# A change to a kernel

A Trainium2 kernel in Tile for eight cores. Each change is traced through the code before it is run; then its result is given, and at the end why.

## The inputs

From the reference program:

~~~python
kernel_name = 'mk_cond_seq_d2_seqx_r4_c2bbf0'
~~~

The reference program's inputs, by name, type and shape, before any split over the cores:

~~~text
x: bfloat16 [4, 512, 256]
cond_256: bfloat16 [4, 64]
L0_cond_Wd: bfloat16 [128, 256]
L0_cond_bd: bfloat16 [128]
L0_cond_Wu: bfloat16 [256, 128]
L0_cond_bu: bfloat16 [256]
L0_cond_Wdd: bfloat16 [32768, 64]
L0_cond_bdd: bfloat16 [32768]
L0_cond_Wdu: bfloat16 [32768, 64]
L0_cond_bdu: bfloat16 [32768]
L1_cond_attn_gamma_w: bfloat16 [256, 64]
L1_cond_attn_beta_w: bfloat16 [256, 64]
L1_cond_W_q: bfloat16 [256, 256]
L1_cond_W_k: bfloat16 [256, 256]
L1_cond_W_v: bfloat16 [256, 256]
L1_cond_W_o: bfloat16 [256, 256]
L1_cond_attn_alpha_w: bfloat16 [256, 64]
L1_cond_ffn_gamma_w: bfloat16 [256, 64]
L1_cond_ffn_beta_w: bfloat16 [256, 64]
L1_cond_gate_w: bfloat16 [1024, 256]
L1_cond_hidden_w: bfloat16 [1024, 256]
L1_cond_out_w: bfloat16 [256, 1024]
L1_cond_out_b: bfloat16 [256]
L1_cond_ffn_alpha_w: bfloat16 [256, 64]
~~~

## The kernel

This version passes the check below.

~~~python
from contextlib import ExitStack
import concourse.bass as bass
from concourse import mybir
AF = mybir.ActivationFunctionType
ALU = mybir.AluOpType
AX = mybir.AxisListType
F32 = mybir.dt.float32
FR = mybir.dt.float32r
BF = mybir.dt.bfloat16
ALL8 = ("core_a", "core_b", "hbm")
P = 128
def input_shard_spec():
    return {
        "x": (("core_a", "core_b"), None, None),
        "L0_cond_Wdd": (ALL8, None),
        "L0_cond_Wdu": (ALL8, None),
        "L0_cond_bdd": (ALL8,),
        "L0_cond_bdu": (ALL8,),
        "L0_cond_Wd": (ALL8, None),
        "L0_cond_Wu": (ALL8, None),
    }
def kernel(tc, ins, outs):
    nc = tc.nc
    with ExitStack() as ctx:
        ctx.enter_context(nc.allow_low_precision(reason="bf16 operands, fp32 accumulation"))
        ctx.enter_context(nc.allow_non_contiguous_dma(reason="small strided loads"))
        sb = ctx.enter_context(tc.sbuf_pool(name="sb", bufs=1))
        ps = ctx.enter_context(tc.psum_pool(name="ps", bufs=1))
        def S2(shape, dt, name):
            return ps.tile(shape, dt, name=name, tag="st", bufs=2)
        def B1(shape, dt, name):
            return ps.tile(shape, dt, name=name, tag="x", bufs=3)
        oa = ps.tile([P, 512], F32, name="oa")
        rcvd = sb.tile([P, 8, 32], BF, name="rcvd")
        rcvu = sb.tile([P, 8, 32], BF, name="rcvu")
        ev = [sb.tile([P, 8, 256], BF, name=f"ev{t}") for t in range(2)]
        ctx.enter_context(tc.manual_schedule())
        V, A, T, G, SP = nc.vector, nc.scalar, nc.tensor, nc.gpsimd, nc.sync
        mm = T.matmul
        nc.scalar.preload_act_table_set("natural_log_exp_and_others")
        wdd = [sb.tile([P, 16, 64], BF, name=f"wdd{c}") for c in range(2)]
        wdu = [sb.tile([P, 16, 64], BF, name=f"wdu{c}") for c in range(2)]
        sdd = ins["L0_cond_Wdd"].rearrange("(p j) h -> p j h", j=32)
        sdu = ins["L0_cond_Wdu"].rearrange("(p j) h -> p j h", j=32)
        for c in range(2):
            SP.dma_start(out=wdd[c][:], in_=sdd[:, 16 * c:16 * c + 16, :])
        cond = ins["cond_256"]
        hb = sb.tile([8, P], BF, name="hb")
        V.memset(hb[:], 0.0)
        warm = sb.tile([P, P], BF, name="warm")
        V.memset(warm[:], 1.0)
        ident = sb.tile([P, P], BF, name="ident")
        V.memset(ident[:], 1.0)
        G.affine_select(ident[:], ident[:], pattern=[[-1, P]], compare_op=ALU.is_equal, fill=0.0, base=0, channel_multiplier=1)
        wd = sb.tile([16, 256], BF, name="wd")
        bdd = sb.tile([16, 256], BF, name="bdd")
        wu = sb.tile([32, P], BF, name="wu")
        bdu = sb.tile([32, P], BF, name="bdu")
        A.dma_start(out=wd[:], in_=ins["L0_cond_Wd"][:, :])
        A.dma_start(out=bdd[:], in_=ins["L0_cond_bdd"].rearrange("(n d) -> n d", d=256))
        for c in range(2):
            SP.dma_start(out=wdu[c][:], in_=sdu[:, 16 * c:16 * c + 16, :])
        G.dma_start(out=hb[0:4, 0:64], in_=cond[:, :])
        G.dma_start(out=hb[4:8, 64:128], in_=cond[:, :])
        G.dma_start(out=wu[:], in_=ins["L0_cond_Wu"][:, :])
        G.dma_start(out=bdu[:], in_=ins["L0_cond_bdu"].rearrange("(d n) -> d n", n=P))
        pid = SP.partition_id()
        half = pid % 2
        bat = pid // 2
        xs = [sb.tile([P, 2, 256], BF, name=f"xs{i}") for i in range(2)]
        x = ins["x"]
        SP.dma_start(out=xs[0][:], in_=x[0, bass.ds(half * 256, 256), :].rearrange("(t p) d -> p t d", p=P))
        SP.dma_start(out=xs[1][:], in_=x[0, bass.ds(256 - half * 256, 256), :].rearrange("(t p) d -> p t d", p=P))
        tb = sb.tile([P, 64], BF, name="tb")
        SP.dma_start(out=tb[:], in_=cond[bass.ds(bat, 1), :].rearrange("a h -> (a h)").partition_broadcast(P))
        bd = sb.tile([P, 2], BF, name="bd")
        for dup in range(2):
            A.dma_start(out=bd[64 * dup:64 * dup + 64, :], in_=ins["L0_cond_bd"].rearrange("(n two) -> n two", two=2))
        bur = sb.tile([1, 256], BF, name="bur")
        A.dma_start(out=bur[:], in_=ins["L0_cond_bu"].rearrange("(a d) -> a d", a=1))
        adw = sb.tile([P, 6, 2, 64], BF, name="adw")
        for i, nm in enumerate(["attn_gamma_w", "attn_beta_w", "attn_alpha_w", "ffn_gamma_w", "ffn_beta_w", "ffn_alpha_w"]):
            SP.dma_start(out=adw[:, i, :, :], in_=ins["L1_cond_" + nm].rearrange("(q two) h -> q two h", two=2))
        ob = sb.tile([P, 2], BF, name="ob")
        SP.dma_start(out=ob[:], in_=ins["L1_cond_out_b"].rearrange("(q two) -> q two", two=2))
        wn = {}
        for nm in ["W_q", "W_k", "W_v"]:
            t = sb.tile([P, 2, 256], BF, name="n" + nm)
            SP.dma_start(out=t[:], in_=ins["L1_cond_" + nm].rearrange("(oh op) d -> op oh d", op=P))
            wn[nm] = t
        wo = sb.tile([P, 2, 256], BF, name="wo")
        SP.dma_start(out=wo[:], in_=ins["L1_cond_W_o"].rearrange("(q two) d -> q two d", two=2))
        gw = sb.tile([P, 8, 256], BF, name="gw")
        hw = sb.tile([P, 8, 256], BF, name="hw")
        ow = sb.tile([P, 2, 1024], BF, name="ow")
        id10 = sb.tile([32, 32], BF, name="id10")
        identf = sb.tile([P, P], FR, name="identf")
        onerow = sb.tile([1, 512], BF, name="onerow")
        ones = warm
        eps = sb.tile([P, 1], F32, name="eps")
        onecol = sb.tile([P, 4], F32, name="onecol")
        win = sb.tile([P, 1], F32, name="win")
        mean_w = sb.tile([P, P], BF, name="mean_w")
        negm = sb.tile([P, 1], F32, name="negm")
        zer = sb.tile([P, 2, 16, 16], F32, name="zer")
        wqT = sb.tile([P, 2, 16, 32], FR, name="wqT")
        wkT = sb.tile([P, 2, 16, 32], FR, name="wkT")
        vaug = sb.tile([P, 4, 16, 17], BF, name="vaug")
        blk4 = sb.tile([P, 4], BF, name="blk4")
        blk = sb.tile([P, 4, 4, 32], BF, name="blk")
        V.memset(zer[:], 0.0)
        V.memset(blk4[:], 1.0)
        G.affine_select(blk4[:], blk4[:], pattern=[[-32, 4]], compare_op=ALU.is_ge, fill=0.0, base=0, channel_multiplier=1)
        G.affine_select(blk4[:], blk4[:], pattern=[[32, 4]], compare_op=ALU.is_ge, fill=0.0, base=15, channel_multiplier=-1)
        V.tensor_scalar_mul(id10[:], ident[0:32, 0:32], 10.0)
        V.memset(onerow[:], 1.0)
        V.memset(eps[:], 1e-6)
        V.memset(blk[:], 0.0)
        V.memset(vaug[:, :, :, 16:17], 1.0)
        V.tensor_copy(identf[:], ident[:])
        V.reduce_sum(onecol[:], ident[:].rearrange("p (j i) -> p i j", i=32)[:, 16:20, :], axis=AX.X)
        V.reduce_sum(win[:], onecol[:], axis=AX.X)
        V.tensor_scalar_mul(negm[:], win[:], -1.005)
        V.tensor_scalar_mul(win[:], win[:], 300.0)
        V.memset(mean_w[:], 1.0 / 256)
        for g in range(4):
            V.tensor_copy(blk[:, g, :, 16 + g], blk4[:])
        V.tensor_copy(wqT[:, :, :, 16:32], zer[:])
        A.copy(wkT[:, :, :, 16:32], zer[:])
        def fill(n):
            for _ in range(n):
                mm(oa[:, 440:512], lhsT=warm[:], rhs=warm[:, 0:72], start=True, stop=True, skip_group_check=True)
        fill(30)
        hT = sb.tile([P, 8], BF, name="hT")
        hypd = oa[:, 0:128].rearrange("p (n r b) -> p n r b", n=16, r=2)
        wT = [sb.tile([P, P, 16], BF, name=f"wT{k}") for k in range(2)]
        def hyp_tp(k, c):
            src = (wdd, wdu)[k][c]
            for hh, cp, al in ((0, V.tensor_copy, S2), (1, A.copy, B1)):
                tp = al([P, 4, P], BF, f"tp{k}{c}{hh}")
                for i in range(4):
                    T.transpose(tp[:, i, :], src[:, 8 * hh + 2 * i:8 * hh + 2 * i + 2, :].rearrange("p a h -> p (a h)"), ident[:])
                cp(wT[k][:, :, 8 * c + 4 * hh:8 * c + 4 * hh + 4], tp[:].rearrange("p i q -> p q i"))
        def bc4(ap, k, n):
            return ap.unsqueeze(2).to_broadcast([k, n, 4])
        hyp_tp(0, 0)
        hyp_tp(0, 1)
        hps = B1([P, 8], BF, "hps")
        T.transpose(hps[:], hb[:], ident[0:8, 0:8])
        V.tensor_copy(hT[:], hps[:])
        for r in range(2):
            mm(hypd[:, :, r, :], lhsT=wd[:, r::2], rhs=bc4(id10[0:16, 0:16], 16, 16), start=(r == 0), stop=False)
            mm(hypd[:, :, r, :], lhsT=bdd[:, r::2], rhs=bc4(ident[0:16, 0:16], 16, 16), start=False, stop=False)
        hyp_tp(1, 0)
        for n in range(16):
            mm(hypd[:, n, :, :], lhsT=wT[0][:, 8 * n:8 * n + 8, :].rearrange("p a b -> p (a b)"), rhs=hT[:], start=False, stop=(n == 15))
        sndd = sb.tile([P, 4, 2, 32], BF, name="sndd")
        sndu = sb.tile([P, 4, 2, 32], BF, name="sndu")
        V.tensor_scalar_mul(
            sndd[:], hypd.rearrange("p n r b -> p b (n r)").unsqueeze(2).to_broadcast([P, 4, 2, 32]), 0.1)
        cc = ctx.enter_context(tc.collective(
            replica_groups=[list(range(8))], shared_outs=[rcvd[:], rcvu[:], ev[0][:], ev[1][:]], sems=4))
        cs = cc.sems
        inc = cc.remote_dma_broadcast_einops(rcvd[:], sndd[:].rearrange("p b e f -> p (b e) f"), remote_sem=cs[0], rearrange="R p S f -> S p R f")
        cc.wait_inc(cs[0], inc, acquire=[rcvd[:]])
        hyp_tp(1, 1)
        hypu_t = B1([P, 512], F32, "hypu")
        hypu = hypu_t[:, 0:128].rearrange("p (d n b) -> p d n b", d=16, n=2)
        for dl2 in range(2):
            for par in range(2):
                o = hypu[64 * dl2:64 * dl2 + 64, :, par, :]
                mm(o, lhsT=wu[:, par::2], rhs=bc4(id10[:, dl2::2], 32, 16), start=(par == 0), stop=False, skip_group_check=True)
                mm(o, lhsT=bdu[:, par::2], rhs=bc4(ident[0:32, dl2:32:2], 32, 16), start=False, stop=False, skip_group_check=True)
        xT = [sb.tile([P, 2, 256], BF, name=f"xT{i}") for i in range(2)]
        up = S2([P, 2, 512], F32, "up")
        def inject(r):
            for t in range(4):
                mm(up[:, r, P * t:P * t + P], lhsT=xs[t // 2][:, t % 2, r::2], rhs=ident[:], start=(t == 0), stop=True, skip_group_check=True)
        for i in range(2):
            xp = B1([P, 2, 256], BF, f"xp{i}")
            for t in range(2):
                for r in range(2):
                    T.transpose(xp[:, r, P * t:P * t + P], xs[i][:, t, r::2], ident[:])
            (V.tensor_copy, A.copy)[i](xT[i][:], xp[:])
            if i == 0:
                inject(0)
        for dl in range(16):
            mm(hypu[:, dl, :, :], lhsT=wT[1][:, 8 * dl:8 * dl + 8, :].rearrange("p a b -> p (a b)"), rhs=hT[:], start=False, stop=True, skip_group_check=True)
        V.tensor_scalar_mul(
            sndu[:], hypu.rearrange("p d n b -> p b (d n)").unsqueeze(2).to_broadcast([P, 4, 2, 32]), 0.1)
        inc = cc.remote_dma_broadcast_einops(rcvu[:], sndu[:].rearrange("p b e f -> p (b e) f"), remote_sem=cs[1], rearrange="R p S f -> S p R f")
        cc.wait_inc(cs[1], inc, acquire=[rcvu[:]])
        G.dma_start(out=gw[:], in_=ins["L1_cond_gate_w"].rearrange("(c p) d -> p c d", p=P))
        G.dma_start(out=hw[:], in_=ins["L1_cond_hidden_w"].rearrange("(c p) d -> p c d", p=P))
        G.dma_start(out=ow[:], in_=ins["L1_cond_out_w"].rearrange("(q two) d -> q two d", two=2))
        rd = rcvd[:].rearrange("p c f -> p (c f)")
        dn = [B1([P, 512], F32, f"dn{par}") for par in range(2)]
        inject(1)
        for r in range(2):
            for i in range(2):
                for par in range(2):
                    for dup in range(2):
                        mm(dn[par][64 * dup:64 * dup + 64, 256 * i:256 * i + 256], lhsT=rd[:, 2 * par + r::4], rhs=xT[i][:, r, :],
                           start=(r == 0 and i == 0), stop=True, skip_group_check=True)
        dnT = [sb.tile([P, 512], BF, name=f"dnT{par}") for par in range(2)]
        V.tensor_scalar(dnT[0][:], dn[0][:], bd[:, 0:1], 0.0, op0=ALU.add, op1=ALU.max)
        A.activation(dnT[1][:], dn[1][:], AF.Relu, bias=bd[:, 1:2])
        for r in range(2):
            mm(up[:, r, :], lhsT=bur[:, r::2], rhs=onerow[:], start=False, stop=True, skip_group_check=True)
        adm = sb.tile([P, 6, 2, 64], BF, name="adm")
        V.tensor_tensor(adm[:], adw[:], tb[:].unsqueeze(1).unsqueeze(1).to_broadcast([P, 6, 2, 64]), op=ALU.mult)
        ada = sb.tile([P, 6, 2], F32, name="ada")
        fob = sb.tile([P, 2], F32, name="fob")
        GA, BA, AA, GF, BF_, AF_ = range(6)
        V.reduce_sum(ada[:], adm[:], axis=AX.X)
        V.tensor_tensor(fob[:], ob[:], ada[:, AF_, :], op=ALU.mult)
        for r in range(2):
            V.tensor_scalar_mul(wo[:, r, :], wo[:, r, :], ada[:, AA, r:r + 1])
        gwT = [sb.tile([P, 8, P], BF, name=f"gwT{r}") for r in range(2)]
        hwT = [sb.tile([P, 8, P], BF, name=f"hwT{r}") for r in range(2)]
        owT = [sb.tile([P, 4, 2, P], BF, name=f"owT{i}") for i in range(2)]
        ru = rcvu[:].rearrange("p c f -> p (c f)")
        sq = [sb.tile([P, 512], BF, name=f"sq{r}") for r in range(2)]
        for par in range(2):
            for r in range(2):
                mm(up[:, r, :], lhsT=ru[64 * r:64 * r + 64, par::2], rhs=dnT[par][64 * r:64 * r + 64, :], start=False, stop=True, skip_group_check=True)
        for r in range(2):
            A.activation(sq[r][:], up[:, r, :], AF.Square)
        def w_tp(nm, src, cp, dst, view):
            tp = B1([P, 2, 2, P], BF, "t" + nm)
            for a in range(2):
                for b in range(2):
                    T.transpose(tp[:, a, b, :], src(a, b), ident[:])
            cp(dst, view(tp))
        wvT = sb.tile([P, 2, 256], FR, name="wvT")
        woT = sb.tile([P, 2, 2, P], BF, name="woT")
        heads = lambda tp: tp[:].rearrange("p r o (h e) -> p r (o h) e", e=16)
        w_tp("q", lambda r, oh: wn["W_q"][:, oh, r::2], A.copy, wqT[:, :, :, 0:16], heads)
        w_tp("k", lambda r, oh: wn["W_k"][:, oh, r::2], V.tensor_copy, wkT[:, :, :, 0:16], heads)
        ms = B1([P, 512], F32, "ms")
        for r in range(2):
            mm(ms[:], lhsT=mean_w[:], rhs=sq[r][:], start=(r == 0), stop=(r == 1))
        rs = sb.tile([P, 512], F32, name="rs")
        x1T = sb.tile([P, 2, 256], FR, name="x1T")
        h1 = sb.tile([P, 2, 512], F32, name="h1")
        h1b = sb.tile([P, 2, 512], FR, name="h1b")
        h1c = sb.tile([P, 2, 512], FR, name="h1c")
        hs = sb.tile([P, 2], F32, name="hs")
        hm = sb.tile([P, 2], F32, name="hm")
        kT = sb.tile([P, 4, 512], FR, name="kT")
        qT = sb.tile([P, 4, 256], FR, name="qT")
        qA = sb.tile([P, 4, 256], FR, name="qA")
        ksq = [sb.tile([P, 512], BF, name=f"ksq{g}") for g in range(4)]
        qsq = [sb.tile([P, 2, 256], BF, name=f"qsq{i}") for i in range(2)]
        R2 = sb.tile([P, 2], F32, name="R2")
        Rl = sb.tile([P, 2], F32, name="Rl")
        Kn = sb.tile([P, 2], F32, name="Kn")
        lnq = sb.tile([P, 256], F32, name="lnq")
        on = sb.tile([P, 2, 256], BF, name="on")
        ssum = sb.tile([P, 4, 2, 4], F32, name="ssum")
        rc = sb.tile([P, 4, 2, 4], F32, name="rc")
        og = oa[:, 256:392].rearrange("p (t j e) -> p t j e", t=2, j=4)
        oT = [sb.tile([P, 256], BF, name=f"oT{ih}") for ih in range(2)]
        pts = {}
        sq2 = sb.tile([P, 2, 2, P], BF, name="sq2")
        rs2 = sb.tile([P, 2, P], F32, name="rs2")
        x2b = sb.tile([P, 2, 2, P], FR, name="x2b")
        h2a = sb.tile([P, 2, 2, P], F32, name="h2a")
        h2 = [sb.tile([P, 2, P], BF, name=f"h2{t}") for t in range(2)]
        aT = [sb.tile([P, 8, P], BF, name=f"aT{t}") for t in range(2)]
        sg = [sb.tile([P, 8, P], BF, name=f"sg{t}") for t in range(2)]
        mine = [sb.tile([P, 256], BF, name=f"mine{t}") for t in range(2)]
        out = outs[0].rearrange("b l d -> (b l) d").rearrange("(R t p) d -> t p R d", t=2, p=P)
        x2 = []
        W = {}
        ops = {}
        def op(name, eng, dur, deps, fn, alloc=None, uses=(), avail=0.0):
            ops[name] = dict(eng=eng, dur=dur, deps=list(deps), fn=fn, alloc=alloc, uses=list(uses), avail=avail)
        def wk_(w, r, g):
            return w[:, r, 4 * g:4 * g + 4, :].rearrange("p a b -> p (a b)")
        def f_h1(r):
            V.scalar_tensor_tensor(h1[:, r, :], up[:, r, :], ada[:, GA, r:r + 1], rs[:], op0=ALU.mult, op1=ALU.mult, accum_out=hs[:, r:r + 1])
        def f_hm(r):
            V.tensor_scalar_mul(hm[:, r:r + 1], hs[:, r:r + 1], -1.0 / 512)
        def f_tp(key, n, mk, dt=BF, shape=None):
            W[key] = B1(shape, dt, key)
            mk(W[key])
        def f_ffn(k, i):
            tp = W[f"tf{k}{i}"] = B1([P, 8, P], BF, f"tf{k}{i}")
            if k < 2:
                for c in range(8):
                    T.transpose(tp[:, c, :], (gw, hw)[k][:, c, i::2], ident[:])
            else:
                for c in range(4):
                    for r in range(2):
                        T.transpose(tp[:, 2 * c + r, :], ow[:, r, P * (4 * i + c):P * (4 * i + c) + P], ident[:])
        def f_ffnev(k, i, cp):
            tp = W[f"tf{k}{i}"]
            if k < 2:
                cp((gwT, hwT)[k][i][:], tp[:])
            else:
                cp(owT[i][:], tp[:].rearrange("p (c r) q -> p c r q", r=2))
        def f_wt(nm):
            tp = W["tw" + nm] = B1([P, 2, 2, P], BF, "tw" + nm)
            for a in range(2):
                for b in range(2):
                    src = wo[:, b, P * a:P * a + P] if nm == "o" else wn["W_v"][:, b, a::2]
                    T.transpose(tp[:, a, b, :], src, ident[:])
        def f_kp(g):
            kp = W[f"kp{g}"] = S2([P, 1024], F32, f"kp{g}") if KPA[g] == "st" else B1([P, 512], F32, f"kp{g}")
            for r in range(2):
                mm(kp[:, 0:512], lhsT=wk_(wkT, r, g), rhs=h1c[:, r, :], start=(r == 0), stop=(r == 1))
        def f_qp(i):
            qp = W[f"qp{i}"] = B1([P, 2, 256], F32, f"qp{i}")
            for g in range(2):
                for r in range(2):
                    mm(qp[:, g, :], lhsT=wk_(wqT, r, 2 * i + g), rhs=h1b[:, r, 0:256], start=(r == 0), stop=(r == 1))
        def blk_(g):
            return blk[:, g].rearrange("p j i -> p (j i)")
        def f_qb(i):
            if i == 0:
                W["qb0"] = B1([P, 256], F32, "qb")
            for g in range(2):
                mm(W["qb0"][:], lhsT=blk_(2 * i + g), rhs=qsq[i][:, g, :], start=(i == 0 and g == 0), stop=(i == 1 and g == 1))
        def f_ksq(g):
            if KSQ[g] == "A":
                A.activation(ksq[g][:], W[f"kp{g}"][:, 0:512], AF.Square)
            else:
                G.tensor_tensor(ksq[g][:], kT[:, g, :].bitcast(F32), kT[:, g, :].bitcast(F32), op=ALU.mult)
        def f_kb(g):
            if g < 2:
                W[f"kb{g}"] = B1([P, 512], F32, f"kb{g}")
            mm(W[f"kb{min(g, 1)}"][:], lhsT=blk_(g), rhs=ksq[g][:], start=(g < 2), stop=(g in (0, 3)))
        def f_kn(i):
            A.activation(Rl[:, i:i + 1], R2[:, i:i + 1], AF.Ln, bias=eps[:])
            A.activation(Rl[:, i:i + 1], Rl[:, i:i + 1], AF.Exp, scale=0.5)
        def f_qA(a, b):
            V.scalar_tensor_tensor(qA[:, a:b, :], lnq[:].unsqueeze(1).to_broadcast([P, b - a, 256]), Kn[:, min(a, 1):min(a, 1) + 1],
                                   qT[:, a:b, :].bitcast(F32), op0=ALU.mult, op1=ALU.add)
        def f_v(t2):
            vp = W[f"vp{t2}"] = B1([P, 2, 256], F32, f"vp{t2}")
            for t in range(2):
                for r in range(2):
                    tt = 2 * t2 + t
                    mm(vp[:, t, :], lhsT=h1b[:, r, P * tt:P * tt + P], rhs=wvT[:, r, :], start=(r == 0), stop=(r == 1))
        def f_st(p, c):
            st = W[f"st{p}{c}"] = S2([P, 2, 2, 256], F32, f"st{p}{c}")
            g = p // 2
            for k2 in range(2):
                for hh in range(2):
                    j = 2 * (p % 2) + hh
                    pr = slice(32 * j, 32 * j + 32)
                    kt = 2 * c + k2
                    mm(st[:, hh, k2, :], lhsT=kT[pr, g, P * kt:P * kt + P], rhs=qA[pr, g, :], start=True, stop=True)
        def f_ex(p, c):
            pts[p, c] = sb.tile([P, 2, 2, 256], BF, name=f"pt{p}{c}", tag="pt", bufs=8)
            A.activation(pts[p, c][:], W[f"st{p}{c}"][:], AF.Exp, scale=0.25)
        def f_pv(p):
            for hh in range(2):
                h = 2 * p + hh
                for t in range(2):
                    for kt in range(4):
                        mm(og[:, t, h % 4, :], lhsT=pts[p, kt // 2][:, hh, kt % 2, P * t:P * t + P], rhs=vaug[:, kt, h, :], start=(kt == 0), stop=(kt == 3))
        def f_norm(g):
            V.tensor_scalar_max(ssum[:, g], og[:, :, :, 16], 1e-36)
            V.reciprocal(rc[:, g], ssum[:, g])
            V.tensor_tensor(
                on[:, :, 64 * g:64 * g + 64].rearrange("p t (j e) -> p t j e", e=16),
                og[:, :, :, 0:16], rc[:, g].unsqueeze(3).to_broadcast([P, 2, 4, 16]), op=ALU.mult)
        def f_otp(ih):
            otp = W[f"otp{ih}"] = B1([P, 256], BF, f"otp{ih}")
            for t in range(2):
                T.transpose(otp[:, P * t:P * t + P], on[:, t, P * ih:P * ih + P], ident[:])
        def f_oT(ih):
            V.tensor_copy(oT[ih][:], W[f"otp{ih}"][:])
        x2 = []
        def proj_a():
            if not x2:
                x2.extend(B1([P, 512], F32, f"x2p{t}") for t in range(2))
            for t in range(2):
                ts = slice(P * t, P * t + P)
                for r in range(2):
                    mm(x2[t][:, P * r:P * r + P], lhsT=identf[:], rhs=x1T[:, r, ts], start=(r == 0), stop=True, skip_group_check=True)
                for r in range(2):
                    mm(x2[t][:, P * r:P * r + P], lhsT=woT[:, 0, r, :], rhs=oT[0][:, ts], start=False, stop=True, skip_group_check=True)
        def proj_b():
            for t in range(2):
                ts = slice(P * t, P * t + P)
                for r in range(2):
                    mm(x2[t][:, P * r:P * r + P], lhsT=woT[:, 1, r, :], rhs=oT[1][:, ts], start=False, stop=True, skip_group_check=True)
                A.activation(sq2[:, t], x2[t][:, 0:256].rearrange("p (r q) -> p r q", r=2), AF.Square)
        def fill2(n):
            for _ in range(n):
                mm(oa[:, 0:256], lhsT=warm[:], rhs=xT[0][:, 0, :], start=True, stop=True, skip_group_check=True)
        CP = {"A": A.copy, "V": V.tensor_copy}
        op("lnm", "A", .57, [], lambda: A.activation(rs[:], ms[:], AF.Ln, bias=eps[:]), uses=["ms"], avail=0.2)
        op("rs", "A", .52, ["lnm"], lambda: A.activation(rs[:], rs[:], AF.Exp, scale=-0.5))
        for r in range(2):
            op(f"h1{r}", "V", .66, ["rs"], lambda r=r: f_h1(r), uses=["up"])
            op(f"hm{r}", "V", .07, [f"h1{r}"], lambda r=r: f_hm(r))
            op(f"h1c{r}", "V", .40, [f"hm{r}"], lambda r=r: V.tensor_scalar_add(h1c[:, r, :], h1[:, r, :], hm[:, r:r + 1]))
            op(f"h1b{r}", "A", .62, [f"h1{r}"], lambda r=r: A.activation(h1b[:, r, :], h1[:, r, :], AF.Identity, bias=ada[:, BA, r:r + 1]))
        op("x1T", "A", .48, ["h11"], lambda: A.copy(x1T[:], up[:, :, 0:256]), uses=["up"])
        op("twv", "T", .28, [], lambda: f_wt("v"), alloc="x")
        op("wv", "V", .60, ["twv"], lambda: V.tensor_copy(wvT[:], W["twv"][:].rearrange("p r o c -> p r (o c)")), uses=["twv"])
        op("two", "T", .28, [], lambda: f_wt("o"), alloc="x")
        op("wo", "A", .50, ["two"], lambda: A.copy(woT[:], W["two"][:]), uses=["two"])
        FE = {(k, i): "V" for k in range(3) for i in range(2)}
        for r in range(2):
            op(f"ows{r}", "V", .35, [], lambda r=r: V.tensor_scalar_mul(ow[:, r, :], ow[:, r, :], ada[:, AF_, r:r + 1]), avail=4.0)
        for (k, i), e in FE.items():
            op(f"tf{k}{i}", "T", .53, ["ows0", "ows1"] if k == 2 else [], lambda k=k, i=i: f_ffn(k, i), alloc="x", avail=5.0)
            op(f"ff{k}{i}", e, .9 if e == "A" else .6, [f"tf{k}{i}"], lambda k=k, i=i, e=e: f_ffnev(k, i, CP[e]), uses=[f"tf{k}{i}"])
        KSQ = "AAAG"
        KPA = ["x", "st", "st", "x"]
        for i in range(2):
            op(f"qp{i}", "T", .55, ["h1b0", "h1b1"], lambda i=i: f_qp(i), alloc="x")
            op(f"qsq{i}", "A", .48, [f"qp{i}"], lambda i=i: A.activation(qsq[i][:], W[f"qp{i}"][:], AF.Square), uses=[f"qp{i}"])
            op(f"qT{i}", "V", .66, [f"qp{i}", f"qsq{i}"], lambda i=i: V.tensor_scalar_add(qT[:, 2 * i:2 * i + 2, :], W[f"qp{i}"][:], win[:]), uses=[f"qp{i}"])
            op(f"qb{i}", "T", .27, [f"qsq{i}", "qp1"] + (["qb0"] if i else []), lambda i=i: f_qb(i), alloc=None if i else "x")
        op("lnl", "A", .40, ["qb1"], lambda: A.activation(lnq[:], W["qb0"][:], AF.Ln, bias=eps[:]), uses=["qb0"])
        op("lne", "A", .31, ["lnl"], lambda: A.activation(lnq[:], lnq[:], AF.Exp, scale=0.5))
        for g in range(4):
            a = KSQ[g] == "A"
            op(f"kp{g}", "T", .55, ["h1c0", "h1c1"], lambda g=g: f_kp(g), alloc=KPA[g])
            op(f"ksq{g}", KSQ[g], .48 if a else 1.25, [f"kp{g}" if a else f"kT{g}"], lambda g=g: f_ksq(g), uses=[f"kp{g}"] if a else [])
            op(f"kT{g}", "V", .66, [f"kp{g}"] + ([f"ksq{g}"] if a else []), lambda g=g: V.tensor_scalar_add(kT[:, g, :], W[f"kp{g}"][:, 0:512], onecol[:, g:g + 1]), uses=[f"kp{g}"])
            op(f"kb{g}", "T", .27, [f"ksq{g}"] + (["kp3"] if g == 1 else [f"kb{g - 1}"] if g > 1 else []), lambda g=g: f_kb(g), alloc="x" if g < 2 else None)
        for i in range(2):
            op(f"R2{i}", "V", .60, ["kb3" if i else "kb0"], lambda i=i: V.reduce_max(R2[:, i:i + 1], W[f"kb{i}"][:], axis=AX.X), uses=[f"kb{i}"])
            op(f"kl{i}", "A", .45, [f"R2{i}"], lambda i=i: f_kn(i))
            op(f"kn{i}", "V", .07, [f"kl{i}"], lambda i=i: V.tensor_tensor(Kn[:, i:i + 1], Rl[:, i:i + 1], negm[:], op=ALU.mult))
        for k, (a, b) in enumerate(((0, 1), (1, 2), (2, 4))):
            op(f"qA{k}", "V", .40 if b - a == 1 else .66, ["lne", f"kn{min(a, 1)}", f"qT{a // 2}"], lambda a=a, b=b: f_qA(a, b))
        for t2 in range(2):
            op(f"vp{t2}", "T", .55, ["h1b0", "h1b1", "wv"], lambda t2=t2: f_v(t2), alloc="x")
            op(f"vv{t2}", "V", .60, [f"vp{t2}"], lambda t2=t2: V.tensor_copy(vaug[:, 2 * t2:2 * t2 + 2, :, 0:16], W[f"vp{t2}"][:].rearrange("p t (h e) -> p t h e", e=16)), uses=[f"vp{t2}"])
        prev = None
        for p in range(8):
            for c in range(2):
                op(f"st{p}{c}", "T", .32, [f"kT{p // 2}", f"qA{min(p // 2, 2)}"] + ([prev.replace("ex", "st")] if prev else []), lambda p=p, c=c: f_st(p, c), alloc="st")
                op(f"ex{p}{c}", "A", .91, [f"st{p}{c}"] + ([prev] if prev else []), lambda p=p, c=c: f_ex(p, c), alloc="pt", uses=[f"st{p}{c}"])
                prev = f"ex{p}{c}"
            op(f"pv{p}", "T", .42, [f"ex{p}0", f"ex{p}1", "vv0", "vv1"] + ([f"pv{p - 1}"] if p else []) + ([f"norm{p // 2 - 1}"] if p >= 2 else []), lambda p=p: f_pv(p), uses=[f"ex{p}0", f"ex{p}1"])
            if p % 2:
                op(f"norm{p // 2}", "V", .62, [f"pv{p}"], lambda p=p: f_norm(p // 2))
        op("otp0", "T", .14, ["norm1"], lambda: f_otp(0), alloc="x")
        op("oT0", "V", .26, ["otp0"], lambda: f_oT(0), uses=["otp0"])
        op("pra", "T", .9, ["oT0", "x1T", "wo"] + [f"qA{g}" for g in range(3)] + ["vv1"] + [f"ff{k}{i}" for k, i in FE], proj_a)
        op("end", "T", 0.0, ["norm3", "pra"], lambda: None)
        def schedule():
            LAT = {("T", "T"): 0.03, ("V", "V"): 0.13, ("A", "A"): 0.15, ("G", "G"): 0.13, ("V", "A"): 0.15, ("A", "V"): 0.15}
            succ = {n: [] for n in ops}
            for n, o in ops.items():
                for d in o["deps"]:
                    succ[d].append(n)
            prio = {}
            def path(n):
                if n not in prio:
                    prio[n] = ops[n]["dur"] + max((path(m) + 0.2 for m in succ[n]), default=0.0)
                return prio[n]
            for n in ops:
                path(n)
            users = {}
            for n, o in ops.items():
                for u in o["uses"]:
                    users.setdefault(u, []).append(n)
            rings = {"x": [None, None, "ms"], "st": [None, "up"], "pt": [None] * 8}
            free = {"T": 0.0, "V": 0.4, "A": 0.05, "G": 0.0}
            end = {}
            todo = set(ops)
            order = []
            def start(n):
                o = ops[n]
                t = max(free[o["eng"]], o["avail"])
                for d in o["deps"]:
                    if d not in end:
                        return None
                    t = max(t, end[d] + LAT.get((ops[d]["eng"], o["eng"]), 0.22))
                if o["alloc"]:
                    old = rings[o["alloc"]][0]
                    if old:
                        for u in users.get(old, []):
                            if u not in end:
                                return None
                            t = max(t, end[u] + 0.22)
                return t
            while todo:
                best = None
                for e in free:
                    cand = [(start(n), n) for n in todo if ops[n]["eng"] == e]
                    cand = [(t, n) for t, n in cand if t is not None]
                    if not cand:
                        continue
                    ts, top = min(cand, key=lambda c: (-prio[c[1]], c[0], c[1]))
                    fit = [(t, n) for t, n in cand if t + ops[n]["dur"] <= ts + 0.12]
                    if fit:
                        ts, top = min(fit, key=lambda c: (-prio[c[1]], c[0], c[1]))
                    if best is None or (ts, -prio[top], top) < best[0]:
                        best = ((ts, -prio[top], top), ts, top)
                _, ts, n = best
                o = ops[n]
                gap = ts - free[o["eng"]]
                if o["alloc"]:
                    rings[o["alloc"]].pop(0)
                    rings[o["alloc"]].append(n)
                free[o["eng"]] = end[n] = ts + o["dur"]
                todo.remove(n)
                order.append((ts, n, gap))
            print("SCHED", [(round(a,2), n) for a, n, g in order])
            return order
        COLS = {"kp": 1024, "qp": 1024, "kb": 512, "qb": 512, "vp": 1024, "tf": 1024, "tw": 512, "st": 256, "pv": 272, "ot": 256, "pr": 2048}
        have, t_last = 800.0, 0.0
        for ts, n, gap in schedule():
            o = ops[n]
            if o["eng"] == "T":
                have = min(have - 1000.0 * (ts - t_last), 1000.0)
                t_last = ts
                while have < 0 and gap > 0.15:
                    fill2(1)
                    have += 256
                    gap -= 0.131
                have += COLS.get(n[:2], 0)
            o["fn"]()
        def post2(x2, t):
            ms2 = x2[:, 256:384]
            for r in range(2):
                mm(ms2, lhsT=mean_w[:], rhs=sq2[:, t, r, :], start=(r == 0), stop=(r == 1))
        def post3(x2, t):
            A.activation(rs2[:, t], x2[:, 256:384], AF.Ln, bias=eps[:])
            A.activation(rs2[:, t], rs2[:, t], AF.Exp, scale=-0.5)
        def post4(x2, t):
            x2v = x2[:, 0:256].rearrange("p (r q) -> p r q", r=2)
            for r in range(2):
                V.scalar_tensor_tensor(h2a[:, t, r, :], x2v[:, r, :], ada[:, GF, r:r + 1], rs2[:, t], op0=ALU.mult, op1=ALU.mult)
            for r in range(2):
                V.tensor_scalar_add(h2[t][:, r, :], h2a[:, t, r, :], ada[:, BF_, r:r + 1])
        def post5(x2, t):
            x2v = x2[:, 0:256].rearrange("p (r q) -> p r q", r=2)
            for r in range(2):
                V.tensor_scalar_add(x2b[:, t, r, :], x2v[:, r, :], fob[:, r:r + 1])
        f_otp(1)
        mn = sb.tile([P, 1], F32, name="mn")
        bad = sb.tile([P, 1], BF, name="bad")
        badi = sb.tile([1, 1], mybir.dt.int32, name="badi")
        V.tensor_reduce(mn[:], ssum[:].rearrange("p g t j -> p (g t j)"), axis=AX.X, op=ALU.min)
        V.tensor_scalar(bad[:], mn[:], 1e-30, None, op0=ALU.is_lt)
        badp = oa[0:1, 400:401]
        mm(badp, lhsT=bad[:], rhs=ones[:, 0:1], start=True, stop=True)
        A.copy(badi[:], badp)
        f_oT(1)
        fill2(2)
        proj_b()
        fill2(3)
        for t in range(2):
            post2(x2[t], t)
        flag = nc.values_load(badi[0:1, 0:1])
        with tc.If(flag > 0):
            kst = sb.tile([P, 512], FR, name="kst")
            qst = sb.tile([P, 256], FR, name="qst")
            qAs = sb.tile([P, 256], FR, name="qAs")
            vst = sb.tile([P, 4, 4, 17], BF, name="vst")
            mneg = sb.tile([P, 2], F32, name="mneg")
            mexp = sb.tile([P, 2, P], BF, name="mexp")
            ons = sb.tile([P, 2, 4, 16], BF, name="ons")
            V.memset(mexp[:], 0.0)
            with tc.For_i(0, 4, 1) as gi:
                V.tensor_copy(kst[:], kT[:, bass.ds(gi, 1), :].rearrange("p a k -> p (a k)").bitcast(F32))
                V.tensor_copy(qst[:], qT[:, bass.ds(gi, 1), :].rearrange("p a k -> p (a k)").bitcast(F32))
                V.tensor_copy(vst[:], vaug[:, :, bass.ds(gi * 4, 4), :])
                for j in range(4):
                    pr = slice(32 * j, 32 * j + 32)
                    s_ = S2([P, 2, 512], F32, f"s{j}")
                    for t in range(2):
                        mm(s_[:, t, :], lhsT=qst[pr, P * t:P * t + P], rhs=kst[pr, :], start=True, stop=True)
                    V.tensor_reduce(mneg[:], s_[:], axis=AX.X, op=ALU.max, negate=True)
                    V.tensor_copy(mexp[:, :, 32 * j + 16:32 * j + 20], mneg[:].unsqueeze(2).to_broadcast([P, 2, 4]))
                qq = oa[:, 0:256]
                mm(qq, lhsT=identf[:], rhs=qst[:], start=True, stop=True)
                for t in range(2):
                    mm(qq[:, P * t:P * t + P], lhsT=mexp[:, t, :], rhs=ident[:], start=False, stop=True, skip_group_check=True)
                A.copy(qAs[:], qq)
                for j in range(4):
                    pr = slice(32 * j, 32 * j + 32)
                    st = S2([P, 4, 256], F32, f"sf{j}")
                    for kt in range(4):
                        mm(st[:, kt, :], lhsT=kst[pr, P * kt:P * kt + P], rhs=qAs[pr, :], start=True, stop=True)
                    pt = sb.tile([P, 4, 256], BF, name=f"pf{j}", tag="pf", bufs=1)
                    A.activation(pt[:], st[:], AF.Exp, scale=0.25)
                    for t in range(2):
                        for kt in range(4):
                            mm(og[:, t, j, :], lhsT=pt[:, kt, P * t:P * t + P], rhs=vst[:, kt, j, :], start=(kt == 0), stop=(kt == 3))
                V.reciprocal(rc[:, 0], og[:, :, :, 16])
                V.tensor_tensor(ons[:], og[:, :, :, 0:16], rc[:, 0].unsqueeze(3).to_broadcast([P, 2, 4, 16]), op=ALU.mult)
                V.tensor_copy(on[:, :, bass.ds(gi * 64, 64)], ons[:].rearrange("p t j e -> p t (j e)"))
            for ih in range(2):
                otp = oa[:, 0:128].bitcast(BF)
                for t in range(2):
                    T.transpose(otp[:, P * t:P * t + P], on[:, t, P * ih:P * ih + P], ident[:])
                V.tensor_copy(oT[ih][:], otp)
            proj_a()
            proj_b()
            for t in range(2):
                post2(x2[t], t)
        fill2(6)
        for t in range(2):
            post3(x2[t], t)
        nc.scalar.preload_act_table_set("silu_and_others")
        for t in range(2):
            post4(x2[t], t)
        for t in range(2):
            post5(x2[t], t)
        def gate_hid(t, c4):
            if (t, c4) == (1, 0):
                gh = [B1([P, 4, P], F32, f"gx{k}")[:] for k in range(2)]
            else:
                gt = S2([P, 2, 4, P], F32, f"gh{t}{c4}")
                gh = [gt[:, k] for k in range(2)]
            for r in range(2):
                for k, w in enumerate((gwT, hwT)):
                    for c in range(4):
                        mm(gh[k][:, c, :], lhsT=w[r][:, 4 * c4 + c, :], rhs=h2[t][:, r, :], start=(r == 0 and c == 0), stop=(r == 1), skip_group_check=True)
            c_ = slice(4 * c4, 4 * c4 + 4)
            A.activation(sg[t][:, c_, :], gh[0], AF.Silu)
            V.tensor_tensor(aT[t][:, c_, :], gh[1], sg[t][:, c_, :], op=ALU.mult)
        fin = [oa[:, 256 * t:256 * t + 256] for t in range(2)]
        cpy = []
        def down(t, c4):
            op = fin[t]
            if c4 == 0:
                for r in range(2):
                    mm(op[:, r::2], lhsT=x2b[:, t, r, :], rhs=identf[:], start=(r == 0), stop=False, skip_group_check=True)
            for c in range(4):
                mm(op.rearrange("p (q r) -> p r q", r=2), lhsT=aT[t][:, 4 * c4 + c, :], rhs=owT[c4][:, c, :, :], start=False, stop=(c4 == 1 and c == 3), skip_group_check=True)
            if c4 == 1:
                cpy.append(A.copy(mine[t][:], op))
                inc = cc.remote_dma_broadcast_einops(ev[t][:], mine[t][:], remote_sem=cs[2 + t], repeat="R p f -> S p R f")
                cc.wait_inc(cs[2 + t], inc, acquire=[ev[t][:]])
        fill2(2)
        gate_hid(0, 0)
        gate_hid(0, 1)
        gate_hid(1, 0)
        down(0, 0)
        down(0, 1)
        gate_hid(1, 1)
        down(1, 0)
        down(1, 1)
        st0 = SP.dma_start(out=out[0], in_=ev[0][:])
        tc.add_manual_dep(st0.ins, cpy[1].ins.name, mybir.DependencyInfo(mybir.DependencyClass.Sync, mybir.DependencyReason.DATA), reason="second gather first")
        SP.dma_start(out=out[1], in_=ev[1][:])
~~~

## The check

Each version is built for the chip and then run in the instruction-level simulator with its race detector on. The run must end, and the outputs must be finite and agree with the reference within bounds. A version can fail by a data race, a semaphore race, a deadlock, NaN or inf, wrong values, a read of memory that it has not written, or a refusal by the build. The simulator fills memory that was never written with NaN and refuses most reads of bytes that still belong to an earlier tile. Tile gives a tile its slot at its first write; tiles of one tag take their slots in the order in which the code first writes them, while other ready work may be reordered; a deadlock over slots is found when the kernel is built.

## Change 1, to the kernel above

~~~diff
--- before.py
+++ after.py
@@ -278,6 +278,11 @@
             ops[name] = dict(eng=eng, dur=dur, deps=list(deps), fn=fn, alloc=alloc, uses=list(uses), avail=avail)
         def wk_(w, r, g):
             return w[:, r, 4 * g:4 * g + 4, :].rearrange("p a b -> p (a b)")
+        pend = [0]
+        def pad(ap):
+            for _ in range(pend[0]):
+                mm(ap, lhsT=warm[:], rhs=xT[0][:, 0, :], start=True, stop=True, skip_group_check=True)
+            pend[0] = 0
         def f_h1(r):
             V.scalar_tensor_tensor(h1[:, r, :], up[:, r, :], ada[:, GA, r:r + 1], rs[:], op0=ALU.mult, op1=ALU.mult, accum_out=hs[:, r:r + 1])
         def f_hm(r):
@@ -308,13 +313,15 @@
                     T.transpose(tp[:, a, b, :], src, ident[:])
         def f_kp(g):
             kp = W[f"kp{g}"] = S2([P, 1024], F32, f"kp{g}") if KPA[g] == "st" else B1([P, 512], F32, f"kp{g}")
+            pad(kp[:, 0:256])
             for r in range(2):
                 mm(kp[:, 0:512], lhsT=wk_(wkT, r, g), rhs=h1c[:, r, :], start=(r == 0), stop=(r == 1))
-        def f_qp(i):
-            qp = W[f"qp{i}"] = B1([P, 2, 256], F32, f"qp{i}")
+        def f_qp(i, r):
+            if r == 0:
+                W[f"qp{i}"] = B1([P, 2, 256], F32, f"qp{i}")
+                pad(W[f"qp{i}"][:, 0, :])
             for g in range(2):
-                for r in range(2):
-                    mm(qp[:, g, :], lhsT=wk_(wqT, r, 2 * i + g), rhs=h1b[:, r, 0:256], start=(r == 0), stop=(r == 1))
+                mm(W[f"qp{i}"][:, g, :], lhsT=wk_(wqT, r, 2 * i + g), rhs=h1b[:, r, 0:256], start=(r == 0 and g == 0), stop=(r == 1), skip_group_check=True)
         def blk_(g):
             return blk[:, g].rearrange("p j i -> p (j i)")
         def f_qb(i):
@@ -330,6 +337,7 @@
         def f_kb(g):
             if g < 2:
                 W[f"kb{g}"] = B1([P, 512], F32, f"kb{g}")
+                pad(W[f"kb{g}"][:, 0:256])
             mm(W[f"kb{min(g, 1)}"][:], lhsT=blk_(g), rhs=ksq[g][:], start=(g < 2), stop=(g in (0, 3)))
         def f_kn(i):
             A.activation(Rl[:, i:i + 1], R2[:, i:i + 1], AF.Ln, bias=eps[:])
@@ -339,6 +347,7 @@
                                    qT[:, a:b, :].bitcast(F32), op0=ALU.mult, op1=ALU.add)
         def f_v(t2):
             vp = W[f"vp{t2}"] = B1([P, 2, 256], F32, f"vp{t2}")
+            pad(vp[:, 0, :])
             for t in range(2):
                 for r in range(2):
                     tt = 2 * t2 + t
@@ -346,6 +355,7 @@
         def f_st(p, c):
             st = W[f"st{p}{c}"] = S2([P, 2, 2, 256], F32, f"st{p}{c}")
             g = p // 2
+            pad(st[:, 0, 0, :])
             for k2 in range(2):
                 for hh in range(2):
                     j = 2 * (p % 2) + hh
@@ -389,9 +399,6 @@
                 for r in range(2):
                     mm(x2[t][:, P * r:P * r + P], lhsT=woT[:, 1, r, :], rhs=oT[1][:, ts], start=False, stop=True, skip_group_check=True)
                 A.activation(sq2[:, t], x2[t][:, 0:256].rearrange("p (r q) -> p r q", r=2), AF.Square)
-        def fill2(n):
-            for _ in range(n):
-                mm(oa[:, 0:256], lhsT=warm[:], rhs=xT[0][:, 0, :], start=True, stop=True, skip_group_check=True)
         CP = {"A": A.copy, "V": V.tensor_copy}
         op("lnm", "A", .57, [], lambda: A.activation(rs[:], ms[:], AF.Ln, bias=eps[:]), uses=["ms"], avail=0.2)
         op("rs", "A", .52, ["lnm"], lambda: A.activation(rs[:], rs[:], AF.Exp, scale=-0.5))
@@ -412,11 +419,12 @@
             op(f"tf{k}{i}", "T", .53, ["ows0", "ows1"] if k == 2 else [], lambda k=k, i=i: f_ffn(k, i), alloc="x", avail=5.0)
             op(f"ff{k}{i}", e, .9 if e == "A" else .6, [f"tf{k}{i}"], lambda k=k, i=i, e=e: f_ffnev(k, i, CP[e]), uses=[f"tf{k}{i}"])
         KSQ = "AAAG"
-        KPA = ["x", "st", "st", "x"]
+        KPA = ["x", "st", "x", "x"]
         for i in range(2):
-            op(f"qp{i}", "T", .55, ["h1b0", "h1b1"], lambda i=i: f_qp(i), alloc="x")
-            op(f"qsq{i}", "A", .48, [f"qp{i}"], lambda i=i: A.activation(qsq[i][:], W[f"qp{i}"][:], AF.Square), uses=[f"qp{i}"])
-            op(f"qT{i}", "V", .66, [f"qp{i}", f"qsq{i}"], lambda i=i: V.tensor_scalar_add(qT[:, 2 * i:2 * i + 2, :], W[f"qp{i}"][:], win[:]), uses=[f"qp{i}"])
+            op(f"qp{i}", "T", .28, ["h1b0"], lambda i=i: f_qp(i, 0), alloc="x")
+            op(f"qr{i}", "T", .28, ["h1b1", f"qp{i}"], lambda i=i: f_qp(i, 1))
+            op(f"qsq{i}", "A", .48, [f"qr{i}"], lambda i=i: A.activation(qsq[i][:], W[f"qp{i}"][:], AF.Square), uses=[f"qp{i}"])
+            op(f"qT{i}", "V", .66, [f"qr{i}", f"qsq{i}"], lambda i=i: V.tensor_scalar_add(qT[:, 2 * i:2 * i + 2, :], W[f"qp{i}"][:], win[:]), uses=[f"qp{i}"])
             op(f"qb{i}", "T", .27, [f"qsq{i}", "qp1"] + (["qb0"] if i else []), lambda i=i: f_qb(i), alloc=None if i else "x")
         op("lnl", "A", .40, ["qb1"], lambda: A.activation(lnq[:], W["qb0"][:], AF.Ln, bias=eps[:]), uses=["qb0"])
         op("lne", "A", .31, ["lnl"], lambda: A.activation(lnq[:], lnq[:], AF.Exp, scale=0.5))
@@ -507,21 +515,25 @@
                 free[o["eng"]] = end[n] = ts + o["dur"]
                 todo.remove(n)
                 order.append((ts, n, gap))
-            print("SCHED", [(round(a,2), n) for a, n, g in order])
             return order
-        COLS = {"kp": 1024, "qp": 1024, "kb": 512, "qb": 512, "vp": 1024, "tf": 1024, "tw": 512, "st": 256, "pv": 272, "ot": 256, "pr": 2048}
+        COLS = {"kp": 1024, "qp": 512, "qr": 512, "kb": 512, "qb": 512, "vp": 1024, "tf": 1024, "tw": 512, "st": 256, "pv": 272, "ot": 256, "pr": 2048}
         have, t_last = 800.0, 0.0
         for ts, n, gap in schedule():
             o = ops[n]
             if o["eng"] == "T":
-                have = min(have - 1000.0 * (ts - t_last), 1000.0)
+                have = min(have - 1050.0 * (ts - t_last), 1000.0)
                 t_last = ts
-                while have < 0 and gap > 0.15:
-                    fill2(1)
-                    have += 256
-                    gap -= 0.131
+                pend[0] = 0
+                if have < 0 and (n[:2] in ("st", "kp", "qp", "vp") or n in ("kb0", "kb1")) and (gap > 0.15 or n[:2] == "st"):
+                    pend[0] = min(int(-have / 256) + 1, max(2, int(gap / 0.14)))
+                    have += 256 * pend[0]
                 have += COLS.get(n[:2], 0)
             o["fn"]()
+        def fill2(n):
+            fz = S2([P, 256], F32, "fz")
+            pend[0] = n
+            pad(fz[:])
+        fill2(4)
         def post2(x2, t):
             ms2 = x2[:, 256:384]
             for r in range(2):
~~~

### Trace

1. The hunks in order.
- `pend`/`pad(ap)`: dummy matmuls, `warm` x `xT[0][:, 0, :]`, 256 fp32 columns, start=True, into a given PSUM tile.
- `f_kp`: pad in `kp[:, 0:256]` (tag x or st).
- `f_qp(i, r)`: split by r, pad in `[:, 0, :]`, start only at r=0, g=0.
- `f_kb`: pad in `kb0`/`kb1`. `f_v`: pad in `vp[:, 0, :]`. `f_st`: pad in `st[:, 0, 0, :]`.
- Old `fill2` on `oa[:, 0:256]` is removed.
- `KPA[2]` moves from st to x.
- New ops `qr{i}`; `qsq`, `qT` depend on them.
- The print is removed; `COLS` and the filler budget change.
- New `fill2` takes an S2 tile `fz`; `fill2(4)` is added after the schedule loop.

2. Names. The old `fill2` was called in the schedule loop and after it. The loop no longer calls it. The first remaining call, `fill2(4)`, follows the new `def`; the later calls (2, 3, 6, 2) come afterwards. `proj_a` and `proj_b` do not use it. `pad` reads `warm` (memset to 1.0) and `xT[0]`, copied from `xp0` long before. Both are BF [128, ...], K=128, M=128, N=256, which is legal. `pend` is set to 0 at each T op and made positive only for st, kp, qp, vp, kb0 and kb1, whose functions all call `pad`. No count leaks to another op.

3. Does a pad corrupt the real sum? For kp: the pad marks columns 0..255 written; then r=0 with start=True on 0:512 clears the bank's bits and overwrites; r=1 adds. kb0 and kb1: `start=(g < 2)` on all 512 columns comes after the pad, and kb2, kb3 add to kb1. vp: t=0, r=0 starts and overwrites the padded half; t=1, r=0 starts again and clears bits only, while t=0 is already complete, so its data stay. The pads vanish in each of these.

4. qp by hand. The tile is [P, 2, 256] fp32 = 2048 bytes, one bank. Op qp0: pad on g=0's columns; g=0 with start=True clears the bits of all 512 columns and writes 0..255; g=1 with start=False finds clear bits on 256..511 and overwrites. This is the idiom the Trainium skill gives in its PSUM page: `first_mm` on the first matmul in the bank only, other groups on disjoint columns. Op qr0: r=1, start=False on both, adding to set bits. Could another op between qp0 and qr0 clear those bits? That needs a start in the same bank, and other ops write other tiles' banks. The old order per group (r=0 then r=1) gives the same sums. `skip_group_check=True` covers the interleaved flags.

5. Is the tile read too early? `qsq` depends on `qr`, and `qT` on `qr` and `qsq`. In the ring model qp's users are qsq and qT, both after qr, so a slot is not handed on before qr is emitted. `h1b1` is a dep of qr while the r=0 half needs only `h1b0`. `f_qp(i, 0)` reads `h1b[:, 0, 0:256]`: consistent.

6. st pads. The tile is two banks: hh=0 in bank 0, hh=1 in bank 1. The pad writes bank 0, columns 0..255, from a K=128 matmul; then K=32 matmuls at rows 32j follow. For p=0: j=0 writes bank 0 and j=1 bank 1, both k2. Each bank sees one 32-row tile. Is the K=128 write followed by a 32-row write a row-tile collision? The TensorE page has matmuls start and complete in program order, and the measured collision is between different row tiles of one tiling mode; the full-height pad shares rows with every row tile. `up[:, 1, :]` already takes K=128, K=1 and K=64-at-row-64 writes in turn. The first real matmul on each 256-column part uses start=True, so k2=0 replaces the padding and k2=1 overwrites its own part.

7. Slots: can kp2 in x lock the ring? Ring x has three slots. The danger is kb1: its user R21 needs kb3, which needs kb2, ksq2 and kp2, so kp2 must not find kb1 as the oldest. kb1 depends on kp3, not on kp2. Priorities: path(kb1) = 0.27 + 0.2 + path(kb2); path(kp2) is at least 0.55 + 0.2 + 0.48 + 0.2 + path(kb2), larger. kp2 needs only h1c0 and h1c1; kb1 also needs ksq1 and kp3. Both face the same ring head, so kp2 is chosen first. The fit rule could slip in a shorter op, but even with kb1 ahead two more x allocations would be needed before it is oldest. If the list did stick, `_, ts, n = best` would fail in the build; nothing computed points there.

8. Other x tiles. qb0 needs qp1 allocated, and its user lnl needs qb1, qsq1, qr1: no further x tile. kp0, kp3: users ksq and kT need none. vp needs wv, whose twv is itself an x tile allocated earlier. `proj_a` takes two x tiles outside the model, but its deps (all ff, all qA, vv1, wo, oT0) finish every modelled x user; otp1 then takes the third.

9. Ring st: [None, "up"]. kp1 takes the free slot and the next st tile takes up's slot, after h10, h11 and x1T. All three read `up` with no need for an st tile. Then st tiles alternate, released by ex ops. The emitted order is a valid serial one, so per-engine queues do not wait in a circle.

10. `fz`: [P, 256] fp32 inside a two-bank st slot; PSUM total stays 1 + 3 + 2x2 = 8 banks. At `fill2(4)` the last st tiles have their exps emitted. Each fz is written only by T and never read, so its release needs only T. Inside the If, `s{j}` takes slots freed that way. After it, fill2(6) takes a slot last used by `sf{j}`, the role gh00 had before. Reusing the name "fz" is the one unseen builder point; default names repeat in loops as a normal use.

11. Does removing writes to `oa[:, 0:256]` leave a read of unwritten bytes? `fin[0]`: r=0 start writes even columns, r=1 overwrites odd ones with bits cleared. `qq` starts with a full 256-column matmul; `otp` is filled by transposes; `og` starts per part. `badp` starts itself. None relied on the filler.

12. Weighing: riskiest are the split qp group, closed by `start=(r == 0 and g == 0)` clearing the bank with `qsq` depending on `qr`, and kp2 in ring x, closed by its higher priority than kb1. Every pad is overwritten by a following start. No fault followed, so the forecast is a pass.

Verdict before the run: it passes the check (chance of passing: 85 in 100).

### Result

The version passed the check.

## Why change 1 passed

A near version deadlocked:

~~~text
concourse.bass_interp.DeadlockException: Deadlock detected!
Tile s0_963 (needed by I-939, BassTileConditionalBlock from kernel.py::570) is waiting for a slot of tag 'st' of pool 'ps' (bufs=2); only 1 of that tag's slots is held (by fz_901), but this control-flow block can't start until as many are free as its body uses.
If the tiles on a line above must be live at the same time, raise bufs= for their tag or give some of them another tag.
Core 0, ins I-1074, InstMatmult from kernel.py::284 deadlocked waiting for instruction I-939, BassTileConditionalBlock from kernel.py::570 to start in instruction I-1074
[cut]
~~~

From that version to this one:

~~~diff
--- before.py
+++ after.py
@@ -522,14 +522,14 @@
             o = ops[n]
             if o["eng"] == "T":
-                have = min(have - 1000.0 * (ts - t_last), 1000.0)
+                have = min(have - 1050.0 * (ts - t_last), 1000.0)
                 t_last = ts
                 pend[0] = 0
                 if have < 0 and (n[:2] in ("st", "kp", "qp", "vp") or n in ("kb0", "kb1")) and (gap > 0.15 or n[:2] == "st"):
-                    pend[0] = min(int(-have / 256) + 1, 3)
+                    pend[0] = min(int(-have / 256) + 1, max(2, int(gap / 0.14)))
                     have += 256 * pend[0]
                 have += COLS.get(n[:2], 0)
             o["fn"]()
-        fz = S2([P, 256], F32, "fz")
         def fill2(n):
+            fz = S2([P, 256], F32, "fz")
             pend[0] = n
             pad(fz[:])
~~~

The easiest place to break is the lifetime of the filler's PSUM tile around `with tc.If(flag > 0):`. The block takes its `s{j}` and `sf{j}` tiles from tag `st`, which has `bufs=2`. By the message, a control-flow block cannot start until as many slots are free as its body uses.

In the near version, `fz = S2([P, 256], F32, "fz")` stood outside `fill2`. One tile served the calls before the block and also `fill2(6)` and `fill2(2)` after it. Its slot could not be released before the block, and the block had to precede those later writes. The message names this: `s0_963` waits for a slot, and only one is held, by `fz_901`.

Here the same line stands inside `def fill2(n):`, so every call has its own tile. The tiles of `fill2(4)`, `fill2(2)` and `fill2(3)` have only TensorE writes, all traced before the block, so their slots come free. `fill2(6)` takes a new tile after it.

The other differing lines, 1050.0 and the `pend[0]` cap, only change filler counts. The original filler wrote `oa`, a permanent tile used inside and outside the block, so it held no `st` slot.

The split qp sum also holds: the one start clears the bank, and g=1 then overwrites.

On a chip. No chip run of this version is shown, and a pass in the simulator leaves that open.

The trace in hindsight. The forecast was right. Step 10 comes nearest: each fz's "release needs only T", and `s{j}` takes slots freed that way. It omits that the whole block waits for its slots, and step 12 ranks qp and kp2 as riskiest instead.

Step 8 is false twice. "kp0, kp3: users ksq and kT": ksq3 runs on G from kT, with `uses=[]`, so kp3's only user is kT3. pra's deps "finish every modelled x user": kT2 reads kp2, now an x tile, and is not among pra's ancestors. What covers it is the ring test in `start`, once three later x allocations follow kp2; six tf ops have `avail=5.0`, so three of them probably follow kp2, though the order is not printed.

Step 12's "Every pad is overwritten by a following start" is also too wide: the pads that `fill2` puts into `fz` have no real sum after them. They are harmless because nothing reads `fz`.

The pass settles, for the simulator, step 10's doubt over repeating the name "fz" and step 7's possible stuck list.

To carry over. When a helper gets its own tile from a pool tag that a Tile `If` body also uses, check whether that tile is accessed both before and after the block. If so, and the order is fixed by `tc.manual_schedule()` as here, it holds a slot the block may need before it can start; a tile made afresh in each call, with all its accesses on one side of the block, does not.
